# A change to a kernel

A Trainium2 kernel in raw Bass. Each change is traced through the code before it is run; then its result is given, and at the end why.

## The inputs

From the reference program:

~~~python
kernel_name = 'mk_adj_resnorm_d2_adj_64_ac3c1c'
~~~

The reference program's inputs, by name, type and shape:

~~~text
x: float32 [4096, 64]
adj: float32 [4096, 4096]
L0_gnn_W1: float32 [64, 64]
L0_gnn_wih1: float32 [192, 64]
L0_gnn_whh1: float32 [192, 64]
L0_gnn_bih1: float32 [192]
L0_gnn_bhh1: float32 [192]
L0_gnn_W2: float32 [64, 64]
L0_gnn_wih2: float32 [192, 64]
L0_gnn_whh2: float32 [192, 64]
L0_gnn_bih2: float32 [192]
L0_gnn_bhh2: float32 [192]
L1_gnn_weight: float32 [64, 64]
L1_gnn_bias: float32 [64]
~~~

## The kernel

This version passes the check below. Parts that the changes do not touch are left out, as marked.

~~~python
from contextlib import ExitStack
import concourse.bass as bass
from concourse import mybir
F32 = mybir.dt.float32
BF16 = mybir.dt.bfloat16
F16 = mybir.dt.float16
U8 = mybir.dt.uint8
U16 = mybir.dt.uint16
I8 = mybir.dt.int8
I32 = mybir.dt.int32
U32 = mybir.dt.uint32
ALU = mybir.AluOpType
ACT = mybir.ActivationFunctionType
AX_X = mybir.AxisListType.X
P = 128
N = 4096
D = 64
CW = 512
NCH = N // CW
KT = CW // P
NT = N // P
NP = NT // 2
PW = 2 * CW
SLOTS = 7
NEIGH = 100
GUARD = NT // 2
EDGE_BIT = 7
CODE_ZERO = (1 << EDGE_BIT) + GUARD
CODE_SHIFT = 27
EXP_ONE = 1 << 23
EPS = 1e-5
ROOT = 0.125
SET_POOL = 14
HW = CW // 2
BLK = KT * CW
TRI = (0, 1, 2, 3, 4, 5, 5, 6)
KEPT = range(1, 5)
M2_BANK = {1: 1, 2: 2, 3: 1, 4: 2, 5: 3, 6: 1, 7: 2}
M2_AFTER = {3: 1, 4: 2, 6: 3, 7: 4}
BY_TURNS = [0, 8, 1, 9, 2, 10, 3, 11, 4, 12, 5, 13, 6, 14, 7, 15]
PAIRS = [list(range(NP)), [2, 4, 3, 5, 8, 9, 10, 11, 6, 12, 7, 13, 0, 14, 1, 15],
# ... lines 42 to 45 left out
QUADS = [(slice(0, 2), slice(2, 4), slice(4, 6), slice(6, 8)),
# ... lines 47 to 51 left out
NEED = [(8, 12, 16)] + [(8, 15, 16)] * 4 + [(8, 13, 16)] * 3
TURN = [(0, 12), (0, 13), (1, 10), (1, 11), (1, 12), (1, 13), (2, 10), (0, 14), (0, 15),
        (1, 14), (1, 15), (2, 11)]
LOADS = [(b, q) for b in range(NCH) for q in PAIRS[b]] + [(NCH + s, q) for s, q in TURN] + \
        [(NCH + s, q) for s in range(2, NCH) for q in range(2 * TRI[NCH - 1 - s], NP)
     if (s, q) not in TURN]
LOAD_AT = {pair: n for n, pair in enumerate(LOADS)}
USED = [1 + max(n for n, (g, q) in enumerate(LOADS) if g == step) for step in range(2 * NCH)]
X_IN = ((0, 1), (1, 2), (2, 4), (4, 8))
X_PART = [n for n, (first, end) in enumerate(X_IN) for _ in range(first, end)]
BIAS_AT = 5
COMBINE = (0, 0, 0, 0, 0, 0, 0, 0)
GATES, SIG, TT, TANH, NEWH, RELU, NODE, TO_MID = 2, 2, 4, 5, 5, 6, 8, 9
FOLD, TO_BF, COUNT, START = 1, 3, 5, 6
KEEP, KEEP_ADD, GUARD_AT = 9, 10, 10
EARLY = NCH - 2
CHAIN_EARLY = {6: {10: 1, 11: 1, 12: 1, 13: 1, 14: 1}, 7: {2: 1, 4: 1, 6: 1, 8: 1, 10: 1}}
BY_SIGN = {6: (8, 9, 11, 13, 14), 7: (1, 8, 9, 11, 13, 14)}
N_EARLY = sum(sum(n.values()) for n in CHAIN_EARLY.values())
ALONG_PAIRS = {1: 8, 2: 10, 3: 12, 4: 12, 5: 11, 6: 11}
FIRST = [NCH * NP, *(NCH * NP + len(TURN) + sum(ALONG_PAIRS[u] for u in range(1, t))
                     for t in range(1, NCH))]
RES_AT = [FIRST[1], *(n + SLOTS + 3 for n in FIRST[1:NCH - 1]), len(LOADS)]
ALONG = 4
ORDER = [(t - 2, i) for t in range(2, 7) for i in range(ALONG)] + \
# ... lines 77 to 80 left out
GATES_END, NODES_END = [(0, 4), (0, 5)], [(5, 0), (6, 0)]
AT = {block: n for n, block in enumerate(ORDER)}
RING = 5 * ALONG
NODE_AT = {1: 4, 2: 4, 3: 4, 4: 4, 5: 4, 6: 4}
SHARE_AT = {t: (0, 0, 4, 4) for t in range(2, 7)}
AHEAD = [(0, 4), (1, 4), (0, 5), (2, 4), (1, 5), (3, 4), (2, 5), (4, 4), (3, 5)]
REST = [block for block in ORDER[RING:] if block not in AHEAD]
PLACES = ["w0", "w1"] + [f"s{i}" for i in range(SLOTS)] + ["m"] + [f"d{i}" for i in range(1, 10)]
AGAIN = ["w0", "w1", "m"] + [f"d{i}" for i in range(1, 10)]
PLACE = {block: ("w0", "w1", "x" if n < 4 * ALONG else "k")[n % 3]
# ... lines 91 to 93 left out
BY_DVE = [AHEAD[4], AHEAD[6]] + [REST[n] for n in (4, 6, 8, 10, 12, 14, 15, 17, 18, 20, 22, 24, 26, 28, 30, 32, 34)]
BY_ACT = [(0, 0), (0, 1), (0, 2), (0, 3), (1, 0), (1, 1), (1, 2), AHEAD[0]] + \
# ... lines 96 to 100 left out
ACT_EXPANDS = {1: (1, 1, 1), 2: (1, 2, 2), 3: (1, 2, 3), 4: (1, 2, 2), 5: (1, 2, 2),
               6: (1, 2, 2), 7: (1, 1, 1), 8: (1, 1, 4)}
DVE_EXPANDS = {1: (0, 0, 0), 2: (0, 0, 0), 3: (0, 0, 0), 4: (0, 0, 1), 5: (0, 0, 1), 6: (0, 0, 0),
               7: (0, 0, 2), 8: (3, 1, 4)}
ACT_END = (1, 1, 1, 1, 1, 1, 1, 0)
DVE_END = (1, 1, 1, 1, 1, 1, 1, 0)
def place_free(block):
    place = PLACE[block]
    before = [n for n in range(AT[block]) if PLACE[ORDER[n]] == place]
    if place[0] == "d":
        before.append(AT[int(place[1:]) // 2, 1 if int(place[1:]) % 2 else 3])
    return max(before) + 1 if before else 0
PLACE_USED = {f"s{i}": 1 + max(n for n in range(len(LOADS)) if n % SLOTS == i)
              for i in range(SLOTS)}
PLACE_USED.update({"m": len(LOADS), "x": NCH * NP, "k": USED[2 * NCH - 3] + 1})
AT_RZ, AT_N, AT_W2, AT_WT = 0, 2 * P, 4 * P, 5 * P
AT_BI, AT_BH, AT_BNI, AT_BNH = AT_WT + D, AT_WT + D + 4, AT_WT + D + 8, AT_WT + D + 10
CONSTS = AT_BNH + 2
OUT_ACT = (0, 2, 4)
def signed(n):
    return n % NP in BY_SIGN.get(n // NP, ())
def masks_before(n):
    by_sign = sum(signed(m) for m in range(n))
    return n - by_sign, by_sign
def tile_step(j, k):
    return 4 * j + 3 - k + (j > 3)
def chain_tiles(first, last):
    return [(n // KT, KT - 1 - n % KT) for n in range(first, last)]
def codes_count(j, k, late=True):
    n = KT * j + KT - 1 - k
    return n + 1 + (N_EARLY if late else 0)
CHAIN = [chain_tiles(*x) for x in ((0, 4), (4, 9), (9, 14), (14, 19), (19, 23), (23, 27), (27, 31),
                                   (31, 32), (32, 32))]
CHAIN_CUT = [(1, 2), (2, 4)] + [(1, 2)] * (NCH - 1)
def build(nc, adj_t, x_pairs, w1, consts, bias, out):
    with ExitStack() as ctx:
        def sb(name, shape, dt):
            return ctx.enter_context(nc.sbuf_tensor(name, shape, dt))
        def sem(name):
            return ctx.enter_context(nc.semaphore(name))
# ... lines 141 to 150 left out
        run = [sb(f"run{i}", [P, N], U8) for i in range(2)]
        s_bf = sb("s_bf", [P, CW], BF16)
        mx = sb("mx", [P, CW], F32)
        m_high = sb("m_high", [P, CW], F32)
        kept = sb("kept", [P, (len(KEPT) + 1) // 2, CW], F32)
        t_n = sb("t_n", [P, HW], F32)
        rz = sb("rz", [P, CW], F32)
        r_g, z_g = rz[:, 0:HW], rz[:, HW:CW]
        zh = r_g
        n_g = sb("n_g", [P, HW], F32)
        x_res = sb("x_res", [P, HW], F32)
        h_c = sb("h_c", [P, HW], F32)
        sq = sb("sq", [P, KT, D], F32)
        x1s = sb("x1s", [P, KT, 2, D], F32)
# ... lines 165 to 189 left out
        start_bias = sb("start_bias", [P, 1], F32)
        m_acc = [ctx.enter_context(nc.psum_tensor(f"m_acc{i}", [P, CW], F32)) for i in range(2)]
        rz_ps, n_ps = [ctx.enter_context(nc.psum_tensor(name, [P, CW], F32))
                       for name in ("rz_ps", "n_ps")]
        r_ps, z_ps, nh_ps, ni_ps = rz_ps[:, 0:HW], n_ps[:, 0:HW], rz_ps[:, HW:CW], n_ps[:, HW:CW]
        node_ps = rz_ps
        out_ps = [ctx.enter_context(nc.psum_tensor(f"out{i}", [P, CW], F32)) for i in range(4)]
        count_ps, spare_ps = out_ps[0], out_ps[3]
        end_ps = out_ps + [m_acc[0], m_acc[1], n_ps, rz_ps]
        def m2_bank(b):
            return out_ps[M2_BANK[b]]
        def acc_bank(g):
            return m2_bank(2 * NCH - 1 - g) if NCH <= g <= NCH + 2 else m_acc[g % 2]
        def kept_part(b):
            half = slice((b % 2) * D, (b % 2 + 1) * D)
            other = slice((1 - b % 2) * D, (2 - b % 2) * D)
            return half, other, (b - KEPT[0]) // 2
        def state_of(g):
            return hx[:, bass.ts(g if g < NCH else 2 * NCH - 1 - g, HW)]
        def block(j, i):
            at = ((NCH - 1 - j) * NCH + NCH - 1 - i) * BLK
            return codes[:, at:at + BLK]
        def dead(n):
            at = ((NCH - 1 - n // 2) * NCH + ALONG + 2 * (n % 2)) * BLK
            return codes[:, at:at + 2 * BLK]
        def weights(j, i):
            place = PLACE[j, i]
            n = int(place[1:] or 0)
            if place[0] == "w":
                return wexp[:, n, :]
            if place[0] == "s":
                return stream[:, n, :].bitcast(BF16)
            if place[0] == "d":
                return dead(n).bitcast(BF16)
            if place == "x":
                return s_in[:, NT * D // 2:].bitcast(BF16)
            if place == "k":
                return kept[:, :, :].rearrange("p a i -> p (a i)").bitcast(BF16)
            return s_mid[:, N // 4:N // 2].bitcast(BF16)
        def support(j):
            if j < 2:
                return sup_0[:, j]
            if j < 6:
                at = dead(0).bitcast(F16)[:, (j - 2) * CW:(j - 1) * CW]
            else:
                at = s_mid[:, 0:CW].bitcast(F16)[:, (j - 6) * CW:(j - 5) * CW]
            return at.rearrange("p (k h d) -> p k h d", h=2, d=D)
        def edges(c, b, first, n):
            at = (c * NCH + b) * BLK + first * CW
            return codes[:, at:at + n * CW]
        def quads(b, which):
            return codes[:, :].bitcast(U16).rearrange(
                "p (c b e) -> p c b e", c=NCH, b=NCH)[:, which, b, :]
        def tile_edges(c, k, dt):
            at = c * NCH * BLK
            return codes[:, at:at + NCH * BLK].bitcast(dt).rearrange(
                "p (b k i) -> p b k i", b=NCH, k=KT)[:, :, k, :]
        def running(n, dt):
            return run[n % 2][:, :].bitcast(dt).rearrange("p (b i) -> p b i", b=NCH)
        def halves(ps):
            return ps[:, :].rearrange("p (k h d) -> p k h d", h=2, d=D)
        def x1b_nodes(i):
            return x1b[:, i * KT * D:(i + 1) * KT * D].rearrange("p (k d) -> p k d", d=D)
        x_in = [sem(f"x_in{i}") for i in range(len(X_IN))]
        w1_in, consts_loaded, bias_in = sem("w1_in"), sem("consts_loaded"), sem("bias_in")
        adj_in = [sem(f"adj_in{i}") for i in range(SLOTS)]
        pair_used, mask_made, sum_made = sem("pair_used"), sem("mask_made"), sem("sum_made")
        signs_read, squares_made = sem("signs_read"), sem("squares_made")
        s_bf_made, count_done, start_made = sem("s_bf_made"), sem("count_done"), sem("start_made")
        guarded, run_made, codes_made = sem("guarded"), sem("run_made"), sem("codes_made")
        xw_done, xw_copied = sem("xw_done"), sem("xw_copied")
        high_copied, m_ready = sem("high_copied"), sem("m_ready")
        m2_copied, m2_kept = sem("m2_copied"), sem("m2_kept")
        state_made, gates_done = sem("state_made"), sem("gates_done")
        rz_made = sem("rz_made")
        t_made, n_made, d_made, h_made = sem("t_made"), sem("n_made"), sem("d_made"), sem("h_made")
        node_done, s_mid_made = sem("node_done"), sem("s_mid_made")
        x_c_in, sq_made, sums_of_sq = sem("x_c_in"), sem("sq_made"), sem("sums_of_sq")
        var_made, rstd_made, x1_made = sem("var_made"), sem("rstd_made"), sem("x1_made")
        bias_centred, x1b_made = sem("bias_centred"), sem("x1b_made")
        sup_high, sup_made = sem("sup_high"), sem("sup_made")
        by_act, by_dve, block_done = sem("by_act"), sem("by_dve"), sem("block_done")
        half_made, y_made = sem("half_made"), sem("y_made")
        o_by_act, o_by_dve = sem("o_by_act"), sem("o_by_dve")
        out_stored = sem("out_stored")
        set_pool, set_dve, scale_made = sem("set_pool"), sem("set_dve"), sem("scale_made")
        w_max_made, bound_done = sem("w_max_made"), sem("bound_done")
        w_s_done, w_s_made, to_sup_done = sem("w_s_done"), sem("w_s_made"), sem("to_sup_done")
        to_sup_made = sem("to_sup_made")
        blk = ctx.enter_context(nc.Block())
        @blk.sync
        def _(sp):
            def load(n):
                g, q = LOADS[n]
                if n >= SLOTS:
                    sp.wait_ge(pair_used, n - SLOTS + 1)
                    if n - SLOTS < NCH * NP:
                        by_dve, by_sign = masks_before(n - SLOTS + 1)
                        if signed(n - SLOTS):
                            sp.wait_ge(signs_read, by_sign)
                        else:
                            sp.wait_ge(mask_made, by_dve)
                sp.dma_start(stream[:, n % SLOTS, :], adj_t[g if g < NCH else 2 * NCH - 1 - g, q])\
                    .then_inc(adj_in[n % SLOTS], 16)
            def load_res(s):
                ch, g = NCH - 1 - s, NCH + s
                if s > 0:
                    sp.wait_ge(h_made, g)
                sp.dma_start(x_res[:, :], x_pairs[:, bass.ts(ch, HW)]).then_inc(x_c_in, 16)
            for b in range(NCH):
                for q in range(NP):
                    load(b * NP + q)
                    if b == BIAS_AT - 1 and q == NP - 1:
                        sp.dma_start(bias_b[:, :, :].rearrange("p k d -> p (k d)"), bias)\
                            .then_inc(bias_in, 16)
            for n in range(NCH * NP, len(LOADS)):
                load(n)
                for s in range(NCH):
                    if n == RES_AT[s]:
                        load_res(s)
            load_res(NCH - 1)
            for i in range(NCH):
                if i in OUT_ACT:
                    sp.wait_ge(o_by_act, OUT_ACT.index(i) + 1)
                else:
                    sp.wait_ge(o_by_dve, i + 1 - sum(a < i for a in OUT_ACT))
                sp.dma_start(out[NCH - 1 - i], o_n[:, i]).then_inc(out_stored, 16)
            sp.wait_ge(out_stored, 16 * NCH)
        @blk.tensor
        def _(pe):
            def x_w1(c):
                pe.wait_ge(x_in[X_PART[c]], 16)
                if c == 0:
                    pe.wait_ge(w1_in, 16)
                if c >= 2:
                    pe.wait_ge(xw_copied, c - 1)
                for k in range(2):
                    last = nc.tensor.matmul((rz_ps, n_ps)[c % 2][:, k * P:(k + 1) * P],
                                            hx[:, (c * 2 + k) * P:(c * 2 + k + 1) * P],
                                            w_1[:, :], start=True, stop=True)
                last.then_inc(xw_done, 1)
            def pair(n, q, state, to, start, stop):
                for u in range(2):
                    t = 2 * q + u
                    last = nc.tensor.matmul(to[D * u:D * (u + 1), :], state[:, t * D:(t + 1) * D],
                                            stream[:, n % SLOTS, u * CW:(u + 1) * CW],
                                            start=start[u], stop=stop)
                return last
            def product1(b, q):
                n = LOAD_AT[b, q]
                pe.wait_ge(adj_in[n % SLOTS], 16 * (n // SLOTS + 1))
                last = pair(n, q, s_in, m_acc[b % 2], [q == PAIRS[b][0]] * 2, q == PAIRS[b][-1])
                twice = [p for p in PAIRS[b] if p < 2 * TRI[b]]
                if q in twice:
                    first = q == twice[0]
                    pe.wait_ge(s_mid_made, q // 2 + 1)
                    if first:
                        if b == 5:
                            pe.wait_ge(to_sup_made, 4)
                        if b in M2_AFTER:
                            pe.wait_ge(m2_kept, KEPT.index(M2_AFTER[b]) + 1)
                    last = pair(n, q, s_mid, m2_bank(b), [first] * 2, q == twice[-1] and b in KEPT)
                last.then_inc(pair_used, 1)
            def product2(s, q):
                g, ch = NCH + s, NCH - 1 - s
                n = LOAD_AT[g, q]
                first = s >= 3 and q == 2 * TRI[ch]
                pe.wait_ge(s_mid_made, q // 2 + 1)
                if first:
                    pe.wait_ge(m_ready, {3: NCH, 4: NCH - 1}.get(s, s + 7))
                    if ch in KEPT:
                        half, _, at = kept_part(ch)
                        pe.wait_ge(m2_kept, len(KEPT))
                        nc.tensor.matmul(acc_bank(g)[half, :], ident2[half, :], kept[half, at, :],
                                         start=True, stop=False)
                pe.wait_ge(adj_in[n % SLOTS], 16 * (n // SLOTS + 1))
                starts = [first and not (ch in KEPT and ch % 2 == u) for u in range(2)]
                pair(n, q, s_mid, acc_bank(g), starts, n == USED[g] - 1).then_inc(pair_used, 1)
            def count(b):
                pe.wait_ge(s_bf_made, b + 1)
                if b >= 1:
                    pe.wait_ge(start_made, b)
                nc.tensor.matmul(count_ps[:, :], tri[:, :], s_bf[:, :],
                                 start=True, stop=True).then_inc(count_done, 1)
            def gates(g):
                layer = g // NCH
                pe.wait_ge(m_ready, g + 1)
                pe.wait_ge(state_made, 2 * (g + 1))
                if g > 0:
                    pe.wait_ge(h_made, g)
                    if layer == 0 or g == NCH:
                        pe.wait_ge(s_mid_made, g)
                    else:
                        pe.wait_ge(x1_made, g - NCH)
                for part, to in enumerate((rz_ps, n_ps)):
                    for e in range(2):
                        nc.tensor.matmul(to[e * D:(e + 1) * D, 0:HW],
                                         w_rz[layer][:, part * D:(part + 1) * D],
                                         mx[:, e * HW:(e + 1) * HW], start=True, stop=True)
                for e in range(2):
                    for part, to in enumerate((rz_ps, n_ps)):
                        rows = slice((1 - part) * D, (2 - part) * D)
                        last = nc.tensor.matmul(to[e * D:(e + 1) * D, HW:CW],
                                                w_n[layer][rows, part * D:(part + 1) * D],
                                                mx[rows, e * HW:(e + 1) * HW],
                                                start=True, stop=True)
                last.then_inc(gates_done, 1)
            def node(g):
                layer = g // NCH
                pe.wait_ge(h_made, g + 1)
                if layer:
                    pe.wait_ge(to_sup_made, 4)
                h, rhs, n = (h_c, to_x1s, 2 * D) if layer else (state_of(g), w_2, D)
                to = node_ps[:, 0:KT * n].rearrange("p (e k n) -> p k e n", e=2, n=n)
                for k in range(2):
                    last = nc.tensor.matmul(to[:, k], h[:, k * P:(k + 1) * P], rhs[:, :],
                                            start=True, stop=True)
                last.then_inc(node_done, 1)
            def share(j, i):
                first, last_j = j == 0, j == NCH - 1
                pe.wait_ge(sup_made, j + 1)
                if (j, i) in BY_DVE:
                    pe.wait_ge(by_dve, BY_DVE.index((j, i)) + 1)
                else:
                    pe.wait_ge(by_act, BY_ACT.index((j, i)) + 1)
                if first:
                    if i == 0:
                        pe.wait_ge(start_made, NCH)
                    elif i < 4:
                        pe.wait_ge(m_ready, NCH + (2, 1, 3)[i - 1])
                    elif i < 6:
                        pe.wait_ge(m_ready, 2 * NCH - 5 + i)
                    elif i == 6:
                        pe.wait_ge(t_made, 2 * 2 * NCH)
                    else:
                        pe.wait_ge(x1_made, NCH)
                w, half = weights(j, i), support(j)
                for t in range(KT):
                    for k in range(KT):
                        last = nc.tensor.matmul(end_ps[i][:, t * P:(t + 1) * P],
                                                w[:, k * CW + t * P:k * CW + (t + 1) * P],
                                                half[:, k, :, :], start=first and t + k == 0,
                                                stop=last_j and t + k == 2 * KT - 2)
                last.then_inc(block_done, 1)
            def pass1(b):
                for q in range(NP):
                    if q == 0 and b >= 2:
                        pe.wait_ge(m_ready, b - 1)
                    if b == 0 and q % 2 == 0:
                        if 0 < q < NP - 2:
                            x_w1(q // 2 + 1)
                        pe.wait_ge(xw_copied, q // 2 + 1)
                    product1(b, PAIRS[b][q])
                    if b == 0 and q == 1:
                        x_w1(1)
                    if b == 0 and q == 11:
                        pe.wait_ge(w_max_made, 1)
                        nc.tensor.matmul(spare_ps[:, 0:1], ones_f[:, :], w_max[0:D, 0:1],
                                         start=True, stop=True).then_inc(bound_done, 1)
                    if b > 0:
                        if q == GATES:
# ... lines 451 to 465 left out
            x_w1(0)
            pe.wait_ge(set_pool, SET_POOL)
            for b in range(NCH):
                pass1(b)
# ... lines 470 to 477 left out
            def chunk2(t, first):
                gates(NCH + t - 1)
                for n in range(ALONG_PAIRS[t] + 1):
                    if n == NODE_AT[t]:
                        node(NCH + t - 1)
                    for i in range(ALONG):
                        if t >= 2 and n == SHARE_AT[t][i]:
                            share(t - 2, i)
                    if n < ALONG_PAIRS[t]:
                        g, q = LOADS[first + n]
                        product2(g - NCH, q)
            for t in range(1, NCH - 1):
                chunk2(t, FIRST[t])
            for n in range(RING, len(ORDER)):
                if ORDER[n] in GATES_END:
                    gates(2 * NCH - 2 + GATES_END.index(ORDER[n]))
                if ORDER[n] in NODES_END:
                    node(2 * NCH - 2 + NODES_END.index(ORDER[n]))
                share(*ORDER[n])
        @blk.scalar
        def _(act):
            def high(g):
                act.wait_ge(pair_used, USED[g])
                if g > 0:
                    act.wait_ge(m_ready, g)
                if g - 1 in KEPT:
                    act.wait_ge(m2_kept, KEPT.index(g - 1) + 1)
                nc.scalar.activation(m_high[0:D, :], acc_bank(g)[D:P, :], ACT.Copy)\
                    .then_inc(high_copied, 1)
            def keep_copy(b):
                half, other, _ = kept_part(b)
                act.wait_ge(pair_used, USED[b])
                act.wait_ge(m_ready, b + 1)
                nc.scalar.activation(m_high[half, :], m2_bank(b)[other, :], ACT.Copy)\
                    .then_inc(m2_copied, 1)
            def sign_mask(b, q):
                n, p = b * NP + q, PAIRS[b][q]
                to = edges(p // 2, b, 2 * (p % 2), 2)
                act.wait_ge(adj_in[n % SLOTS], 16 * (n // SLOTS + 1))
                nc.scalar.activation(to.bitcast(I8), stream[:, n % SLOTS, :], ACT.Sign)\
                    .then_inc(signs_read, 1)
                act.wait_ge(signs_read, masks_before(n)[1] + 1)
                nc.scalar.activation(to, to.bitcast(I8), ACT.Square).then_inc(squares_made, 1)
            def to_bf(b):
                act.wait_ge(sum_made, 6 * (b + 1))
                if b > 0:
                    act.wait_ge(count_done, b)
                nc.scalar.activation(s_bf[:, :], sums[:, 0:CW // 2].bitcast(U8), ACT.Copy)\
                    .then_inc(s_bf_made, 1)
            def sigmoids(g):
                layer = g // NCH
                for part in range(2):
                    act.wait_ge(gates_done, g + 1)
                    if g > 0:
                        act.wait_ge(d_made, 3 * g)
                    nc.scalar.activation(rz[:, bass.ts(part, HW)], (r_ps, z_ps)[part], ACT.Sigmoid,
                                         bias=b_rz[:, 2 * layer + part:2 * layer + part + 1])\
                        .then_inc(rz_made, 1)
            def tanh(g):
                layer = g // NCH
                act.wait_ge(t_made, 2 * (g + 1))
                nc.scalar.activation(n_g[:, :], t_n[:, :], ACT.Tanh,
                                     bias=b_ni[:, layer:layer + 1]).then_inc(n_made, 1)
            def relu(g):
                act.wait_ge(d_made, 3 * (g + 1))
                nc.scalar.activation(state_of(g), t_n[:, :], ACT.Relu).then_inc(h_made, 1)
            def state(g):
                if g < NCH:
                    act.wait_ge(x_in[X_PART[g]], 16)
                else:
                    act.wait_ge(h_made, NCH)
                if g > 0:
                    act.wait_ge(gates_done, g)
                for e in range(2):
                    nc.scalar.activation(mx[D:P, e * HW:(e + 1) * HW],
                                         state_of(g)[e * D:(e + 1) * D, :], ACT.Copy)\
                        .then_inc(state_made, 1)
            def to_s_mid(c):
                act.wait_ge(node_done, c + 1)
                nc.scalar.activation(s_mid[:, bass.ts(c, KT * D)], node_ps[:, 0:KT * D], ACT.Copy)\
                    .then_inc(s_mid_made, 1)
            def start_run(b):
                act.wait_ge(count_done, b + 1)
                nc.scalar.activation(run[0][:, bass.ts(b, CW)], count_ps[:, :], ACT.Relu,
                                     bias=start_bias[:, :]).then_inc(start_made, 1)
            def square(s):
                act.wait_ge(node_done, NCH + s + 1)
                if s > 0:
                    act.wait_ge(sums_of_sq, s)
                nc.scalar.activation(sq[:, :, :], halves(node_ps)[:, :, 0, :], ACT.Square,
                                     scale=ROOT).then_inc(sq_made, 1)
            def split_high(s):
                act.wait_ge(x1_made, s + 1)
                if s == 2:
                    act.wait_ge(block_done, AT[0, 3] + 1)
                if s == 6:
                    act.wait_ge(pair_used, len(LOADS))
                nc.scalar.activation(support(s)[:, :, 0, :], sup_f, ACT.Copy).then_inc(sup_high, 1)
            def expand(j, i):
                act.wait_ge(codes_made, codes_count(j, 0))
                if place_free((j, i)):
                    act.wait_ge(block_done, place_free((j, i)))
                if PLACE[j, i] in PLACE_USED:
                    act.wait_ge(pair_used, PLACE_USED[PLACE[j, i]])
                nc.scalar.activation(weights(j, i).bitcast(U16), block(j, i), ACT.Relu,
                                     bias=code_bias[:, :], scale=float(P)).then_inc(by_act, 1)
            def load_x(n):
                at = slice(X_IN[n][0] * HW, X_IN[n][1] * HW)
                act.dma_start(hx[:, at], x_pairs[:, at]).then_inc(x_in[n], 16)
            load_x(0)
            act.dma_start(w_1[:, :], w1).then_inc(w1_in, 16)
            load_x(1)
            load_x(2)
            act.wait_ge(xw_done, 1)
            load_x(3)
            act.wait_ge(pair_used, 2)
            act.dma_start(const[:, :], consts).then_inc(consts_loaded, 16)
            act.wait_ge(set_pool, SET_POOL)
            state(0)
            act.wait_ge(set_dve, 3)
            for b in range(1, NCH):
                for q in range(NP):
                    if q == 0:
                        high(b - 1)
                    if q == SIG:
                        sigmoids(b - 1)
                    if q == TO_BF:
                        to_bf(b - 1)
                    if q == TANH:
                        tanh(b - 1)
                        state(b)
                    if q == RELU:
                        relu(b - 1)
                    if q == START:
                        start_run(b - 1)
                    if q == TO_MID:
                        to_s_mid(b - 1)
                    if q == KEEP and b - 1 in KEPT:
                        keep_copy(b - 1)
                    if signed(b * NP + q):
                        sign_mask(b, q)
            high(NCH - 1)
            to_bf(NCH - 1)
            sigmoids(NCH - 1)
            tanh(NCH - 1)
            relu(NCH - 1)
            start_run(NCH - 1)
            to_s_mid(NCH - 1)
            state(NCH)
            high(NCH)
            made = 0
            def expand_next(n):
                nonlocal made
                for _ in range(n):
                    expand(*BY_ACT[made])
                    made += 1
            for t in range(1, NCH + 1):
                g = NCH + t - 1
                before_square, before_split, after = ACT_EXPANDS[t]
                sigmoids(g)
                tanh(g)
                if t < NCH:
                    high(g + 1)
                    state(g + 1)
                expand_next(before_square)
                square(t - 1)
                expand_next(before_split)
                split_high(t - 1)
                expand_next(after)
            for i in range(NCH):
                act.wait_ge(y_made, i + 1)
                nc.scalar.activation(ysq[:, i], y[:, i], ACT.Square, scale=ROOT)\
                    .then_inc(sq_made, 1)
                expand_next(ACT_END[i])
                if i - 2 in OUT_ACT:
                    b = i - 2
                    act.wait_ge(rstd_made, NCH + b + 1)
                    for k in range(KT):
                        last = nc.scalar.activation(o_n[:, b, k, :], y[:, b, k, :],
                                                    ACT.Copy, scale=rstd[:, b, k:k + 1])
                    last.then_inc(o_by_act, 1)
        @blk.gpsimd
        def _(pool):
            nc.gpsimd.memset(ident2[:, :], 0.0).then_inc(set_pool, 1)
            nc.gpsimd.memset(tri[:, :], -1.0).then_inc(set_pool, 1)
            nc.gpsimd.memset(code_bias[:, :], -float(P * CODE_ZERO)).then_inc(set_pool, 1)
            nc.gpsimd.memset(centre[:, :], -1.0 / D).then_inc(set_pool, 1)
            nc.gpsimd.memset(stat[:, :, :], 0.0).then_inc(set_pool, 1)
            nc.gpsimd.memset(ones_f[:, :], 1.0).then_inc(set_pool, 1)
            nc.gpsimd.memset(start_bias[:, :], float(NEIGH)).then_inc(set_pool, 1)
            nc.gpsimd.memset(to_x1s[:, :], 0.0).then_inc(set_pool, 1)
            nc.gpsimd.memset(mhalf[:, :], -0.5).then_inc(set_pool, 1)
            pool.wait_ge(set_pool, 9)
            nc.gpsimd.affine_select(out=ident2[:, :], in_=ident2[:, :], compare_op=ALU.not_equal,
                                    fill=1.0, base=0, pattern=[[-1, D]],
                                    channel_multiplier=1).then_inc(set_pool, 2)
            nc.gpsimd.affine_select(out=tri[:, :], in_=tri[:, :], compare_op=ALU.is_gt, fill=0.0,
                                    base=0, pattern=[[-1, P]], channel_multiplier=1)\
                .then_inc(set_pool, 1)
            pool.wait_ge(set_pool, 12)
            nc.gpsimd.affine_select(out=ident2[:, :], in_=ident2[:, :], compare_op=ALU.not_equal,
                                    fill=1.0, base=-D, pattern=[[-1, D]],
                                    channel_multiplier=1).then_inc(set_pool, 2)
            def to_rstd(n, r):
                pool.wait_ge(var_made, n + 1)
                nc.gpsimd.tensor_tensor(rstd[:, r, :], var[:, r, :], mhalf[:, :], ALU.pow)                    .then_inc(rstd_made, 1)
            for s in range(NCH):
                to_rstd(s, 0)
            for i in range(NCH):
                to_rstd(NCH + i, i)
        @blk.vector
        def _(dve):
            def xw_copy(c):
                dve.wait_ge(xw_done, c + 1)
                at = s_in[:, c * KT * D:(c + 1) * KT * D]
                nc.vector.tensor_copy(
                    at.rearrange("p (h k d) -> p k h d", h=2, k=2),
                    (rz_ps, n_ps)[c % 2][:, 0:KT * D].rearrange("p (k h d) -> p k h d", h=2, k=2))\
                    .then_inc(xw_copied, 1)
            def weight_max():
                dve.wait_ge(consts_loaded, 16)
                nc.vector.tensor_reduce(w_max[0:D, 0:1], w_t[0:D, :], AX_X, ALU.max,
                                        apply_absolute_value=True).then_inc(w_max_made, 1)
            def constants():
                dve.wait_ge(bound_done, 1)
                nc.vector.tensor_scalar(w_max[:, 1:2], spare_ps[:, 0:1], 2.0 ** -100, None,
                                        ALU.max).then_inc(set_dve, 1)
                dve.wait_ge(set_dve, 1)
                nc.vector.tensor_scalar(w_max[:, 2:3].bitcast(I32), w_max[:, 1:2].bitcast(I32),
                                        0x7F800000, None, ALU.bitwise_and).then_inc(set_dve, 1)
                nc.vector.tensor_tensor(b_rz[:, :], b_i, b_h, ALU.add)\
                    .then_inc(set_dve, 1)
                dve.wait_ge(set_dve, 2)
                nc.vector.tensor_scalar(w_max[:, 3:4].bitcast(I32), w_max[:, 2:3].bitcast(I32),
                                        -1.0, 254.0 * EXP_ONE, ALU.mult, ALU.add)\
                    .then_inc(set_dve, 1)
                dve.wait_ge(set_pool, SET_POOL)
                nc.vector.tensor_tensor(centre[:, :], centre[:, :], ident2[:, :], ALU.add)\
                    .then_inc(set_dve, 1)
                dve.wait_ge(set_dve, 5)
                nc.vector.tensor_scalar(centre_s[:, :], centre[:, :], w_max[:, 3:4], 2.0 ** 7,
                                        ALU.mult, ALU.mult).then_inc(scale_made, 1)
                nc.vector.tensor_scalar(unscale[:, :], w_max[:, 2:3], 2.0 ** (CODE_SHIFT - 7),
                                        None, ALU.mult).then_inc(set_dve, 1)
            def centre_bias():
                dve.wait_ge(bias_in, 16)
                nc.vector.tensor_reduce(stat[:, 0, :], bias_b[:, :, :], AX_X, ALU.add)\
                    .then_inc(bias_centred, 1)
                dve.wait_ge(bias_centred, 1)
                nc.vector.tensor_scalar(stat[:, 1, :], stat[:, 0, :], -1.0 / D, None, ALU.mult)\
                    .then_inc(bias_centred, 1)
                dve.wait_ge(bias_centred, 2)
                nc.vector.tensor_tensor(bias_b[:, :, :], bias_b[:, :, :],
                                        stat[:, 1, :].unsqueeze(2).to_broadcast([P, KT, D]),
                                        ALU.add).then_inc(bias_centred, 1)
            def mask(b, q):
                n, p = b * NP + q, PAIRS[b][q]
                dve.wait_ge(adj_in[n % SLOTS], 16 * (n // SLOTS + 1))
                nc.vector.tensor_scalar(edges(p // 2, b, 2 * (p % 2), 2), stream[:, n % SLOTS, :],
                                        0.0, None, ALU.not_equal).then_inc(mask_made, 1)
            def sum_quads(b, part):
                to = sums.rearrange("p (c e) -> p c e", c=2)
                by_dve, by_sign = masks_before(b * NP + NEED[b][part])
                dve.wait_ge(mask_made, by_dve)
                if by_sign:
                    dve.wait_ge(squares_made, by_sign)
                if part == 0:
                    if b > 0:
                        dve.wait_ge(s_bf_made, b)
                    left, right = quads(b, QUADS[b][0]), quads(b, QUADS[b][1])
                else:
                    dve.wait_ge(sum_made, 6 * b + part)
                    left, right = to, quads(b, QUADS[b][part + 1])
                nc.vector.tensor_tensor(to, left, right, ALU.add).then_inc(sum_made, 1)
            def fold_sums(b):
                for step, n in enumerate((2 * CW, CW, CW // 2)):
                    dve.wait_ge(sum_made, 6 * b + 3 + step)
                    nc.vector.tensor_tensor(sums[:, 0:n], sums[:, 0:n], sums[:, n:2 * n], ALU.add)\
                        .then_inc(sum_made, 1)
            def guard(late):
                dve.wait_ge(start_made, NCH if late else EARLY)
                at = run[0][:, EARLY * CW:] if late else run[0][:, 0:EARLY * CW]
                nc.vector.tensor_scalar(at.bitcast(U16), at.bitcast(U16), float(GUARD * 257),
                                        None, ALU.add).then_inc(guarded, 1)
            def chain(j, k, late=True):
                c, n, i = NCH - 1 - j, tile_step(j, k), codes_count(j, k, late)
                to = slice(0, NCH) if KT * j + KT - 1 - k >= N_EARLY else \
                    slice(EARLY, NCH) if late else slice(0, EARLY)
                if n == 0:
                    dve.wait_ge(guarded, 2 if late else 1)
                if i > 1:
                    dve.wait_ge(run_made, i - 1 + (j > 3))
# ... lines 770 to 783 left out
            def keep_add(b):
                half, _, at = kept_part(b)
                dve.wait_ge(m2_copied, KEPT.index(b) + 1)
                nc.vector.tensor_tensor(kept[half, at, :], m2_bank(b)[half, :], m_high[half, :],
                                        ALU.add).then_inc(m2_kept, 1)
            def combine(g):
                dve.wait_ge(pair_used, USED[g])
                dve.wait_ge(high_copied, g + 1)
                if g > 0:
                    dve.wait_ge(gates_done, g)
                nc.vector.tensor_tensor(mx[0:D, :], acc_bank(g)[0:D, :], m_high[0:D, :], ALU.add)\
                    .then_inc(m_ready, 1)
            def n_input(g):
                layer = g // NCH
                dve.wait_ge(rz_made, 2 * g + 1)
                dve.wait_ge(gates_done, g + 1)
                if g > 0:
                    dve.wait_ge(h_made, g)
                nc.vector.scalar_tensor_tensor(t_n[:, :], nh_ps, b_nh[:, layer:layer + 1],
                                               r_g, ALU.add, ALU.mult).then_inc(t_made, 1)
                dve.wait_ge(t_made, 2 * g + 1)
                dve.wait_ge(rz_made, 2 * g + 2)
                nc.vector.tensor_tensor(t_n[:, :], t_n[:, :], ni_ps, ALU.add)\
                    .then_inc(t_made, 1)
            def new_h(g):
                dve.wait_ge(rz_made, 2 * g + 2)
                dve.wait_ge(t_made, 2 * g + 2)
                nc.vector.tensor_tensor(zh, state_of(g), z_g, ALU.mult).then_inc(d_made, 1)
                dve.wait_ge(n_made, g + 1)
                nc.vector.scalar_tensor_tensor(t_n[:, :], z_g, -1.0, n_g[:, :], ALU.add, ALU.mult)\
                    .then_inc(d_made, 1)
                dve.wait_ge(d_made, 3 * g + 2)
                nc.vector.tensor_tensor(t_n[:, :], zh, t_n[:, :], ALU.subtract).then_inc(d_made, 1)
            def residual(g):
                dve.wait_ge(d_made, 3 * (g + 1))
                dve.wait_ge(x_c_in, 16 * (g - NCH + 1))
                dve.wait_ge(node_done, g)
                nc.vector.scalar_tensor_tensor(h_c[:, :], t_n[:, :], 0.0, x_res[:, :],
                                               ALU.max, ALU.add).then_inc(h_made, 1)
            early = 0
            xw_copy(0)
# ... lines 825 to 866 left out
            def sum_squares(n, r, src):
                dve.wait_ge(sq_made, n + 1)
                if n > 0:
                    dve.wait_ge(var_made, min(n, NCH))
                nc.vector.tensor_reduce(stat[:, r, :], src, AX_X, ALU.add).then_inc(sums_of_sq, 1)
            def add_eps(n, r):
                dve.wait_ge(sums_of_sq, n + 1)
                nc.vector.tensor_scalar(var[:, r, :], stat[:, r, :], EPS, None, ALU.add)                    .then_inc(var_made, 1)
            def make_x1s(s):
                dve.wait_ge(rstd_made, s + 1)
                if s > 0:
                    dve.wait_ge(sup_made, s)
                    dve.wait_ge(x1b_made, s)
                nc.vector.tensor_tensor(x1s[:, :, :, :].rearrange("p k h d -> p k (h d)"),
                                        node_ps[:, :].rearrange("p (k n) -> p k n", k=KT),
                                        rstd[:, 0, :].unsqueeze(2).to_broadcast([P, KT, 2 * D]),
                                        ALU.mult).then_inc(x1_made, 1)
            def add_bias(s):
                dve.wait_ge(x1_made, s + 1)
                dve.wait_ge(bias_centred, 3)
                if s == NCH // 2:
                    dve.wait_ge(block_done, 1 + max(n for n in range(RING) if PLACE[ORDER[n]] == "x"))
                nc.vector.tensor_tensor(x1b_nodes(s), x1, bias_b[:, :, :], ALU.add)\
                    .then_inc(x1b_made, 1)
            def split_low(s):
                dve.wait_ge(sup_high, s + 1)
                nc.vector.tensor_tensor(support(s)[:, :, 1, :], sup_f, support(s)[:, :, 0, :],
                                        ALU.subtract).then_inc(sup_made, 1)
            def expand(j, i):
                dve.wait_ge(codes_made, codes_count(j, 0))
                if place_free((j, i)):
                    dve.wait_ge(block_done, place_free((j, i)))
                if PLACE[j, i] in PLACE_USED:
                    dve.wait_ge(pair_used, PLACE_USED[PLACE[j, i]])
                nc.vector.tensor_scalar(weights(j, i).bitcast(U16), block(j, i), float(P),
                                        -float(P * CODE_ZERO), ALU.mult, ALU.add)\
                    .then_inc(by_dve, 1)
            made = 0
            def expand_next(n):
                nonlocal made
                for _ in range(n):
                    expand(*BY_DVE[made])
                    made += 1
# ... lines 910 to 939 left out
            def scale_out(i):
                dve.wait_ge(rstd_made, NCH + i + 1)
                nc.vector.tensor_tensor(o_n[:, i], y[:, i],
                                        rstd[:, i, :].unsqueeze(2).to_broadcast([P, KT, D]),
                                        ALU.mult).then_inc(o_by_dve, 1)
            def end_part(i, part):
                return halves(end_ps[i])[:, :, part, :]
# ... lines 947 to 964 left out
def kernel(x, adj, L0_gnn_W1, L0_gnn_wih1, L0_gnn_whh1, L0_gnn_bih1, L0_gnn_bhh1, L0_gnn_W2,
# ... lines 966 to 993 left out
    arrays = {
# ... lines 995 to 999 left out
        "bias": np.tile(np.asarray(L1_gnn_bias), (P, KT)),
    }
    nc = bacc.Bacc("TRN2", target_bir_lowering=False, num_devices=1, dynamic_dma_scratch_size=1024)
    aps = {name: nc.dram_tensor(f"in_{name}", a.shape, mybir.dt.from_np(a.dtype),
                                kind="ExternalInput").ap() for name, a in arrays.items()}
    out = nc.dram_tensor("out_nodes", (N, D), F32, kind="ExternalOutput").ap()
# ... lines 1006 to 1009 left out
~~~

## The check

Each version is built for the chip and then run in the instruction-level simulator with its race detector on. The run must end, and the outputs must be finite and agree with the reference within bounds. A version can fail by a data race, a semaphore race, a deadlock, NaN or inf, wrong values, a read of memory that it has not written, or a refusal by the build. The simulator fills memory that was never written with NaN and refuses most reads of bytes that still belong to an earlier tile.

## Change 1, to the kernel above

~~~diff
--- before.py
+++ after.py
@@ -260,7 +260,7 @@
         xw_done, xw_copied = sem("xw_done"), sem("xw_copied")
         high_copied, m_ready = sem("high_copied"), sem("m_ready")
         m2_copied, m2_kept = sem("m2_copied"), sem("m2_kept")
-        state_made, gates_done = sem("state_made"), sem("gates_done")
+        state_made, half_state, gates_done = sem("state_made"), sem("half_state"), sem("gates_done")
         rz_made = sem("rz_made")
         t_made, n_made, d_made, h_made = sem("t_made"), sem("n_made"), sem("d_made"), sem("h_made")
         node_done, s_mid_made = sem("node_done"), sem("s_mid_made")
@@ -374,7 +374,8 @@
             def gates(g):
                 layer = g // NCH
                 pe.wait_ge(m_ready, g + 1)
-                pe.wait_ge(state_made, 2 * (g + 1))
+                pe.wait_ge(state_made, g + 1)
+                pe.wait_ge(half_state, g + 1)
                 if g > 0:
                     pe.wait_ge(h_made, g)
                     if layer == 0 or g == NCH:
@@ -548,10 +549,8 @@
                     act.wait_ge(h_made, NCH)
                 if g > 0:
                     act.wait_ge(gates_done, g)
-                for e in range(2):
-                    nc.scalar.activation(mx[D:P, e * HW:(e + 1) * HW],
-                                         state_of(g)[e * D:(e + 1) * D, :], ACT.Copy)\
-                        .then_inc(state_made, 1)
+                nc.scalar.activation(mx[D:P, 0:HW], state_of(g)[0:D, :], ACT.Copy)\
+                    .then_inc(state_made, 1)
             def to_s_mid(c):
                 act.wait_ge(node_done, c + 1)
                 nc.scalar.activation(s_mid[:, bass.ts(c, KT * D)], node_ps[:, 0:KT * D], ACT.Copy)\
@@ -681,7 +680,19 @@
             def to_rstd(n, r):
                 pool.wait_ge(var_made, n + 1)
                 nc.gpsimd.tensor_tensor(rstd[:, r, :], var[:, r, :], mhalf[:, :], ALU.pow)                    .then_inc(rstd_made, 1)
+            def state(g):
+                if g < NCH:
+                    pool.wait_ge(x_in[X_PART[g]], 16)
+                else:
+                    pool.wait_ge(h_made, NCH)
+                if g > 0:
+                    pool.wait_ge(gates_done, g)
+                nc.gpsimd.tensor_copy(mx[D:P, HW:CW], state_of(g)[D:P, :]).then_inc(half_state, 1)
+            for g in range(NCH + 1):
+                state(g)
             for s in range(NCH):
+                if s < NCH - 1:
+                    state(NCH + s + 1)
                 to_rstd(s, 0)
             for i in range(NCH):
                 to_rstd(NCH + i, i)
~~~

### Trace

1. The diff, hunk by hunk.
- Hunk 1 declares one new semaphore, `half_state`.
- Hunk 2, `gates(g)` on TensorE: the wait on `state_made` falls from `2 * (g + 1)` to `g + 1`, and a wait `half_state >= g + 1` is added.
- Hunk 3, `state(g)` on ScalarE: only the `e = 0` copy stays, `mx[64:128, 0:256]` from `state_of(g)[0:64, :]`, one increment of `state_made`.
- Hunk 4, GpSimd: a new `state(g)` copies `state_of(g)[64:128, :]` into `mx[64:128, 256:512]` and increments `half_state`. It is issued for g = 0..8, then as `state(NCH + s + 1)` ahead of `to_rstd(s, 0)` for s = 0..6.

2. Counts. ScalarE calls `state(0)`, `state(b)` for b = 1..7, `state(NCH)`, and `state(g + 1)` for t = 1..7, which is g + 1 = 9..15. That is 16 calls in order, so `state_made` is g + 1 after `state(g)`. GpSimd issues g = 0..8, then 9..15, also 16 in order. `gates(0)` needs 1 and 1, `gates(7)` needs 8 and 8, `gates(15)` needs 16 and 16. Each semaphore has one incrementing engine. The increment for g + 1 sits behind `wait_ge(gates_done, g + 1)`, which follows TensorE's wait for g + 1, so each wait is met by exactly one increment. In the printed lines only `gates` waits on `state_made`. The counts agree.

3. Operands. `mx` is F32 in SBUF. `state_of(g)` is a slice of `hx`, which is loaded by DMA, so it lies in SBUF; the Trainium skill, "PSUM — Partial Sum Buffer", states that DMA and GpSimd have no access to PSUM, and no PSUM operand appears here. Source and destination are both partitions 64..127, 256 columns, so the half that stays on its partitions is the one moved. The declaration of `hx` is left out. One more semaphore stays below the 256 on the core, of which some are reserved. Nothing here is illegal.

4. Writes of `mx[64:128, 256:512]` against its readers. The readers are the matmuls of `gates`: `mx[:, e * HW:(e + 1) * HW]` and `mx[rows, ...]` with e = 1. Read after write is held by `pe.wait_ge(half_state, g + 1)`. Write after read is held by `pool.wait_ge(gates_done, g)`, whose increment rides on the last matmul; the Trainium skill, "TensorE: Matmul & The Clock Gate", states that matmuls complete in program order. Two successive GpSimd writes are separated by the chain `half_state`, `gates(g)`, `gates_done`. `combine` writes `mx[0:D, :]` and ScalarE writes columns 0:256, both disjoint from this region.

5. Read of `hx` in layer 0, read after write. `X_PART` is [0, 1, 2, 2, 3, 3, 3, 3]. `pool.wait_ge(x_in[X_PART[g]], 16)` covers the DMA of chunk g: g = 0 waits on `x_in0`, g = 3 on `x_in2`, g = 7 on `x_in3`. Each of these has a single DMA, so 16 means landed.

6. Read of `hx` in layer 0, write after read. `relu(g)` overwrites `state_of(g)` on ScalarE. Before the change the read was on ScalarE itself; now it is on another engine. Can `relu(g)` write chunk g while GpSimd still reads it? `relu(g)` waits `d_made >= 3 * (g + 1)`. The first of those three increments, in `new_h(g)`, follows `dve.wait_ge(rz_made, 2 * g + 2)`. `sigmoids(g)` increments `rz_made` after `act.wait_ge(gates_done, g + 1)`. `gates(g)` begins after `pe.wait_ge(half_state, g + 1)`, which the copy raises on completion. For g = 0: half_state 1, gates_done 1, rz_made 2, d_made 3. For g = 7: 8, 8, 16, 24. The new wait in `gates` orders the read before the overwrite.

7. Read of `hx` in layer 1. `state_of(8)` is chunk 7, `state_of(15)` is chunk 0. `pool.wait_ge(h_made, NCH)` is met by the eighth `relu`, so all eight chunks hold the new state; ScalarE is in order and each earlier `relu(g)` was waited on through `pe.wait_ge(h_made, g + 1)`. Later increments of `h_made` come from `residual(g)`, g >= 8. Could one of them fill the count of 8? `residual(8)` waits `d_made >= 27`, behind `gates(8)`, behind `half_state >= 9`, behind this very wait. For g = 9..15 the value 8 was already passed at g = 8 on the same queue. `residual` writes `h_c`, not `hx`, so no printed line writes `hx` in layer 1. The declarations of `x1b`, `y` and `o_n` are left out; ScalarE's copy reads the same chunk under the same waits and the same release through `gates(g)`.

8. Neighbours on GpSimd: the constants. The new copies come after the last `affine_select`, and `set_pool` reaches 9 + 2 + 1 + 2 = 14 = `SET_POOL` without any new wait ahead of it. The copy touches neither `ident2` nor `tri`. `to_rstd` touches `rstd`, `var`, `mhalf`, none shared with the copy, so the warning about Q7 cores reading partitions that another core wrote has no case here.

9. Deadlock in layer 0. GpSimd `state(g)` waits on a DMA and on `gates_done >= g`; `gates(g - 1)` needs `half_state >= g` from the previous GpSimd instruction. Nothing else is queued on GpSimd between g = 0 and g = 8. `state(8)` needs `gates_done >= 8` and `h_made >= 8`, from `gates(7)` and `relu(7)`, neither of which needs a later GpSimd instruction. `load_x(3)` waits only on `xw_done >= 1`.

10. Deadlock in layer 1. The order is state(9), to_rstd(0), state(10), to_rstd(1), ..., state(15), to_rstd(6), to_rstd(7). Does `state(9 + s)` block a `to_rstd` that its own wait needs? It waits `gates_done >= 9 + s`, from `gates(8 + s)`. That needs `half_state >= 9 + s` (earlier on the queue) and, for s >= 1, `x1_made >= s`, from `make_x1s(s - 1)` after `rstd_made >= s`, which is `to_rstd(s - 1)`, earlier on the queue. `to_rstd(s)` waits `var_made >= s + 1`, downstream of `square(s)` and `node(8 + s)`, which TensorE issues after `gates(8 + s)`. So the new wait was already implied by the wait of the `to_rstd` behind it, and delays no old dependency. With numbers: s = 0, `state(9)` at gates_done 9, `to_rstd(0)` after node_done 9. For s = 3, `state(12)` at gates_done 12 needs x1_made 3. For s = 6, `state(15)` at gates_done 15 from `gates(14)` at block (0, 4); `gates(15)` then needs half_state 16 and x1_made 7, given by `state(15)` and `to_rstd(6)` in that order. The calls of `gates(0..7)` and the VectorE order are left out. No cycle arises from the new waits.

11. Removed block. The loop over `e` carried no wait; the three waits above it remain. Values are unchanged, since a copy of `state_of(g)[64:128, :]` lands in the same bytes. The shared port pair makes GpSimd and VectorE block each other for one instruction, which costs time only.

12. Weighing. Counts, operands, orderings and queue order all closed. The riskiest new access is the GpSimd read of `hx` chunk g against `relu(g)`, closed by `pe.wait_ge(half_state, g + 1)` through `gates_done`, `rz_made` and `d_made`. The forecast is a pass.

Verdict before the run: it passes the check (chance of passing: 90 in 100).

### Result

The version failed with a data race.

~~~text
RaceCondition: Serialization hazard (Pool instruction with Q7 core 4 reading SBUF partitions 64-79 then Pool instruction with Q7 core 0 reading SBUF partitions 64-79): the earlier instruction is Pool instruction #17 and engine Pool is only synchronized with Pool instructions through #16 when the current instruction issues; two Q7 cores both reading, or both writing, the same 16 SBUF partitions at the same time can corrupt data and hang the Pool engine (seen on trn2 hardware). Make the Pool engine wait for the earlier instruction's completion before it issues the current one.
Earlier instruction:
I-3567 :  PL TensorScalarAffineSelect out=[dt.float32@ident2_set:[[64, 128], [1, 64]]] in=[R[Pool_val_1065353216_3568], dt.float32@ident2_set:[[64, 128], [1, 64]]] base=-64 pattern=[[-1, 64]] channel_multiplier=1 compare_op=AluOpType.not_equal fill_value=nan  update:S[set_pool]+=2
Current instruction:
I-3571 :  PL TensorCopy wait:S[x_in0]>=16 out=[dt.float32@mx_set+33024:[[512, 64], [1, 256]]] in=[dt.float32@hx_set+131072:[[2048, 64], [1, 256]]]  update:S[half_state]++1
~~~

## Trying a fix

The message pairs Pool #17, the last `affine_select` on `ident2`, with the first copy, `state(0)`. The select starts at partition 0, so core 4 has 64-79; the copy's operands start at 64, so core 0 has 64-79. `state(0)` waits only for `x_in0` at 16, and Pool is synchronised through #16 by `set_pool` at 12. The new `state` loop set this off. It must wait for #17's increment, 12 + 2 = 14 = `SET_POOL`. The same slip lies between `state(NCH + s + 1)` and `to_rstd(s, 0)`, whose operands span all partitions: `var_made` follows `half_state` 9 + s, while this copy raises 10 + s. A wait for `NCH + s + 2` there is needed. The reverse order is closed: `gates(8 + s)` waits for `x1_made` at s, behind `to_rstd(s - 1, 0)`.

~~~diff
--- before.py
+++ after.py
@@ -689,4 +689,5 @@
                     pool.wait_ge(gates_done, g)
                 nc.gpsimd.tensor_copy(mx[D:P, HW:CW], state_of(g)[D:P, :]).then_inc(half_state, 1)
+            pool.wait_ge(set_pool, SET_POOL)
             for g in range(NCH + 1):
                 state(g)
@@ -694,4 +695,5 @@
                 if s < NCH - 1:
                     state(NCH + s + 1)
+                    pool.wait_ge(half_state, NCH + s + 2)
                 to_rstd(s, 0)
             for i in range(NCH):
~~~

The first wait counts `set_pool` up to its full 14, and the second counts 10 to 16 of `half_state`, each raised by an earlier Pool instruction, so neither can deadlock. Both changes of core mapping then have a completed predecessor, and the reverse change rests on the chain through `x1_made` and `gates_done`. The left-out declarations of `x1b`, `y` and `o_n` remain the main risk. Chance of passing: 88 in 100.

The patched version passed the check.

The run confirms that the two waits together pass the check; no chip ran the patched version. They cure the fault and keep the split of the copies. Given up is the overlap at each switch: the first copy cannot start before the last `affine_select` ends, nor `to_rstd(s, 0)` before the copy ahead of it. Neither wait was run without the other, so the need for the one on `half_state` rests on the code.

## Why change 1 failed

The rule comes from the message: two Q7 cores must not both read, or both write, the same 16 SBUF partitions at once, whatever the tensors. A Pool instruction hands its partitions to the cores counted from its operands' start partition. In the kernel before the change every printed GpSimd operand was sliced `[:, ...]`, so each core kept its partitions from one instruction to the next, and no wait was needed for this. The message says that the overlap was seen to corrupt data and hang on trn2.

The trace in hindsight. Step 8 visited the right neighbours and closed wrongly: "The copy touches neither `ident2` nor `tri`... so the warning about Q7 cores reading partitions that another core wrote has no case here." It compared tensors only, and closed because the one warning it knew did not apply.

The printed code showed what was new: `mx[D:P, HW:CW]` and `state_of(g)[D:P, :]` start at partition 64. Step 3 noted partitions 64..127 but never asked which core serves them. Step 5 saw that `state(0)` waits on `x_in0`, a DMA's semaphore, and nothing placed it after the last `affine_select`.

Step 8 cleared `to_rstd` the same way, though the chain in step 10 ends one copy short of the one just ahead. Step 12's "orderings and queue order all closed" is therefore false. So is its choice of the read of `hx` against `relu(g)` as the riskiest new access, since that order was closed and the one against the last `affine_select` was open. The counts in steps 2, 5, 6 and 10 hold.

To carry over. When a change adds a GpSimd instruction whose operands start at a partition other than 0, check that a completion wait on GpSimd's own queue, direct or through a chain, or an explicit drain separates it from the GpSimd instructions before it and after it whose operands start at another partition. The check applies where both read, or both write, the same 16 SBUF partitions, even if they share no tensor.
